# A change to a kernel

A Trainium2 kernel in raw Bass for eight cores. Each change is traced through the code before it is run; then its result is given, and at the end why.

## The inputs

From the reference program:

~~~python
kernel_name = 'mk_conv_seq_d1_conv_nhwc64_785c9d'
~~~

The reference program's inputs, by name, type and shape, before any split over the cores:

~~~text
x: float32 [2, 256, 64, 64]
L0_conv_spiral_eye: float32 [4096, 4096]
L0_conv_despiral_eye: float32 [4096, 4096]
L0_conv_despiral_r_eye: float32 [4096, 4096]
L0_conv_ln_gamma: float32 [256]
L0_conv_ln_beta: float32 [256]
L0_conv_m1_in_proj: float32 [256, 1024]
L0_conv_m1_conv_w: float32 [512, 4]
L0_conv_m1_conv_b: float32 [512]
L0_conv_m1_x_proj: float32 [512, 48]
L0_conv_m1_dt_w: float32 [16, 512]
L0_conv_m1_dt_b: float32 [512]
L0_conv_m1_A_log: float32 [512, 16]
L0_conv_m1_D: float32 [512]
L0_conv_m1_out_proj: float32 [512, 256]
L0_conv_m2_in_proj: float32 [256, 1024]
L0_conv_m2_conv_w: float32 [512, 4]
L0_conv_m2_conv_b: float32 [512]
L0_conv_m2_x_proj: float32 [512, 48]
L0_conv_m2_dt_w: float32 [16, 512]
L0_conv_m2_dt_b: float32 [512]
L0_conv_m2_A_log: float32 [512, 16]
L0_conv_m2_D: float32 [512]
L0_conv_m2_out_proj: float32 [512, 256]
L0_conv_conv_w: float32 [256, 512]
L0_conv_conv_b: float32 [256]
~~~

## The kernel

This version passes the check below. Parts that the changes do not touch are left out, as marked.

~~~python
from contextlib import ExitStack
import concourse.bass as bass
from concourse import mybir
F32 = mybir.dt.float32
BF16 = mybir.dt.bfloat16
I32 = mybir.dt.int32
ALU = mybir.AluOpType
ACT = mybir.ActivationFunctionType
CORES = 8
P = 128
BATCH, DIM, L = 2, 256, 4096
DIRS = 2
SHARES = CORES // BATCH
LO = L // SHARES
DIN, DS, DTR, TAPS = 512, 16, 16, 4
T = 512
NCH = L // T
KD = DIM // P
KI = DIN // P
NT = L // P
NTO = LO // P
NEYE = NT + DIRS * NTO
UNITS = DIRS * NCH
TC = T // P
PAD = TAPS - 1
EPS = 1e-5
SP_CLIP = 40.0
W = 2 * DS
LAG = 3
RING = 5
HALVES = 2
KH = KI // HALVES
PAIRS = DS // 2
STEPS_PER_UNIT = HALVES * PAIRS
BLOCKS = 4
B_RING, C_RING = 2, 4
X_RING = 8
PIECES = 4
PIECE = NT // PIECES
EYE_RING = 8
EARLY_TILES = 8
EARLY_RING = EYE_RING + 8
C_LAG = 3
SILU_AFTER = 5
FLAG_UNIT = UNITS - 1
STEPS = {0: [("x0", 1), ("x1", 1)], 1: [("x2", 1), ("x3", 1)], 2: [("c0", 1)], 3: [("c1", 1)], 4: [("c2", 1)], 5: [("c3", 1)],
         7: [("proj", 1)], 8: [("d0", 1), ("d1", 1)], 13: [("d2", 1), ("d3", 1)]}
MAKE = (2, 0, 9, 0)
GRAB = (0, 0, 1, 9)
SOFT_AT = {(8, 0): (0, 0), (8, 1): (0, 1), (8, 2): (1, 0), (8, 3): (1, 1), (9, 0): (2, 0), (9, 1): (2, 1),
           (13, 0): (0, 2), (13, 1): (0, 3), (13, 2): (1, 2), (13, 3): (1, 3), (14, 0): (2, 2), (14, 1): (2, 3)}
STEP_SIZES = {9: (0, 1), 14: (2, 3)}
SUMS_AT = {(10, 2): (0, 0, 0), (10, 3): (0, 0, 1), (2, 2): (-1, 1, 0), (2, 3): (-1, 1, 1)}
GATHER_UNITS = 6
def pool_two(n):
    return (1, 6, 11) if n < GATHER_UNITS else (1, 4, 7, 10, 13) if n < NCH else (1, 5, 9, 13)
def vector_blocks(g):
    n, s = divmod(g, STEPS_PER_UNIT)
    return BLOCKS - 2 if s in pool_two(n) else BLOCKS - 1
def find_steps():
    at = {EARLY_TILES: 1, EARLY_TILES + 1: 3, EARLY_TILES + 2: 5, EARLY_TILES + 3: 7}
    for i in range(EARLY_TILES + 4, NT):
        n, slot = divmod(i - EARLY_TILES - 2, 4)
        at[i] = n * STEPS_PER_UNIT + (3, 7, 11, 15)[slot]
    for i in range(NT, NEYE):
        n, half = divmod(i - NT, 2)
        at[i] = (n + GATHER_UNITS) * STEPS_PER_UNIT + (7, 15)[half]
    return at
FIND_AT = find_steps()
GATHER_LATER, MOMENTS_LATER, NORM_LATER = 2, 3, 4
TURN_AT = {i: (i // TC - 2) * STEPS_PER_UNIT + 12 for i in range(EARLY_TILES, NT)}
BUSY_TILES = EARLY_TILES + 4
REREAD_FROM = FIND_AT[NT - 1] + 4
class Piece:
    def __init__(self, i, h, find, count_step):
        self.i, self.h, self.find, self.count_step = i, h, find, count_step
        self.cell = PIECES * i + h
        self.need = FIND_AT[i] if find else count_step
def eye_stream():
    pieces = []
    for i in range(EARLY_TILES, NEYE):
        for h in range(PIECES):
            later = None
            if i >= NT:
                later = FIND_AT[i] + 1 + h
            elif i >= BUSY_TILES and h >= 2:
                later = FIND_AT[i] + (1 if h == 2 else 3)
# ... lines 88 to 95 left out
STREAM = eye_stream()
COUNT_ORDER = sorted((j for j, p in enumerate(STREAM) if p.count_step is not None), key=lambda j: STREAM[j].count_step)
COUNT_AT = {STREAM[j].count_step: j for j in COUNT_ORDER}
SEARCHED = {p.cell: j for j, p in enumerate(STREAM) if p.find}
COUNTED = {j: k + 1 for k, j in enumerate(COUNT_ORDER)}
RELOAD = 3
def reload_steps():
    at, last = {}, 0
    for j in range(EYE_RING, len(STREAM)):
        p = STREAM[j - EYE_RING]
        last = max(last, (p.need if p.count_step is None else p.count_step) + RELOAD)
        at.setdefault(last, []).append(j)
    return at
RELOAD_AT = reload_steps()
def early_turns(slot):
    return sum(p % EARLY_RING == slot for p in range(PIECES * EARLY_TILES))
def block_products(kind, n):
    return [(kind + str(j), n) for j in range(KI)]
OUTS = DIRS * NTO
LAST = UNITS - 1
SECOND_FROM = 4
def after_scan_products():
    at = {}
    for e in range(NTO):
        at.setdefault((NCH - 1 + e) * STEPS_PER_UNIT + 10, []).append(("a", e))
        at.setdefault((NCH - 1 + e) * STEPS_PER_UNIT + 12, []).append(("z", e))
        at.setdefault((NCH + e) * STEPS_PER_UNIT + 11, []).append(("y", e))
        at.setdefault((NCH + e) * STEPS_PER_UNIT + 12, []).insert(0, ("o", e))
    for i in range(NTO):
        at.setdefault(LAST * STEPS_PER_UNIT + SECOND_FROM + i, []).append(("a", NTO + i))
        at.setdefault(LAST * STEPS_PER_UNIT + SECOND_FROM + i + 1, []).insert(0, ("z", NTO + i))
    return at
POST_AT = after_scan_products()
Z_ROWS_AT = {(NCH - 1 + e) * STEPS_PER_UNIT + 8 if e < NTO else LAST * STEPS_PER_UNIT + SECOND_FROM + e - NTO - 1: e
             for e in range(OUTS)}
Y_ROWS_AT = {(NCH + e) * STEPS_PER_UNIT + 8: e for e in range(NTO)}
GATE_AT = {(NCH + e) * STEPS_PER_UNIT + 10: e for e in range(NTO)}
STORE_X_AT = {FIND_AT[i] + 8: i for i in range(EARLY_TILES, NT)}
STORE_Y_LOW, STORE_Y_HIGH, LOAD_X = 15, 7, 12
class Plan:
    def __init__(self, again):
        self.again = again
        first = (block_products("x", 0) + block_products("c", 0) + [("proj", 0)] + block_products("d", 0))
        if not again:
            first = ([("f", 0), ("f", 1), ("f", 2), ("n", 0), ("f", 3), ("n", 1), ("n", 2), ("n", 3)]
                     + block_products("x", 0) + [("f", 4), ("c0", 0), ("c1", 0), ("f", 5), ("c2", 0), ("c3", 0), ("n", 4),
                                                 ("proj", 0), ("n", 5), ("f", 6)] + block_products("d", 0)
                     + [("f", 7), ("n", 6), ("n", 7)])
        self.first = first
        self.products = first + [p for n in range(UNITS) for s in range(STEPS_PER_UNIT) for p in self.step(n, s)]
        self.index = {p: i for i, p in enumerate(self.products)}
    def step(self, n, s):
        g = n * STEPS_PER_UNIT + s
        mine = []
# ... lines 150 to 162 left out
    def __init__(self, arena):
        self.arena, self.at = arena, 0
    def take(self, n):
        a = self.arena[:, self.at:self.at + n]
        self.at += n
        assert self.at <= self.arena.shape[1], (self.at, self.arena.shape)
        return a
class Layout:
    def __init__(self, arena):
# ... lines 172 to 185 left out
        self.w_out = [c.take(KI * DIM).rearrange("p (k n) -> p k n", k=KI) for _ in range(DIRS)]
# ... lines 187 to 190 left out
        self.conv_diag = c.take(KI * TAPS * P).rearrange("p (k a n) -> p k a n", k=KI, a=TAPS)
        self.x_in_words = c.take(2 * KD * T)
        self.x_in = [self.x_in_words[:, b * KD * T:(b + 1) * KD * T].rearrange("p (k n) -> p k n", k=KD) for b in range(2)]
        self.x_pre = c.take(KI * (T + PAD)).rearrange("p (k n) -> p k n", k=KI)
        self.xs = [c.take(KI * T).rearrange("p (k n) -> p k n", k=KI) for _ in range(2)]
        self.y_tok = c.take(TC * KH * P).rearrange("p (q n) -> p q n", q=TC)
        self.delta_low = c.take(KH * T).rearrange("p (k n) -> p k n", k=KH)
        self.delta_high = [c.take(KH * T).rearrange("p (k n) -> p k n", k=KH) for _ in range(2)]
        self.u = c.take(KI * T).rearrange("p (k n) -> p k n", k=KI)
        self.b_bc = [c.take(2 * T) for _ in range(B_RING)]
        self.c_bc = [c.take(2 * T) for _ in range(C_RING)]
        self.proj = c.take(T)
        self.state = [c.take(DS * KI).rearrange("p (s k) -> p s k", s=DS) for _ in range(DIRS)]
        self.z_turned = c.take(KD * P).rearrange("p (k n) -> p k n", k=KD)
        self.z_first = c.take(DIN)
        late = c.take(NTO * DIM + 2 * DIN)
        self.got = late[:, 0:NTO * DIM].rearrange("p (i n) -> p i n", i=NTO)
        self.y_rows = late[:, NTO * DIM:NTO * DIM + DIN]
        self.y_turned = late[:, NTO * DIM + DIN:].rearrange("p (k n) -> p k n", k=KI)
        folds = Carve(late)
        self.op_t = [folds.take(KD * DIN).rearrange("p (k n) -> p k n", k=KD) for _ in range(DIRS)]
        self.cw_t = [folds.take(KD * DIM).rearrange("p (k n) -> p k n", k=KD) for _ in range(DIRS)]
        self.eye_words = c.take(EYE_RING * PIECE * P)
        hb_words = c.take(RING * KI * T)
        self.hb = [hb_words[:, i * KI * T:(i + 1) * KI * T].rearrange("p (k n) -> p k n", k=KI) for i in range(RING)]
        early = Carve(hb_words)
        pieces = [self.eye_words[:, i * PIECE * P:(i + 1) * PIECE * P] for i in range(EYE_RING)]
        self.eye = pieces + [early.take(PIECE * P) for _ in range(EARLY_RING - EYE_RING)]
        self.x_tok = c.take(X_RING * DIM).rearrange("p (i n) -> p i n", i=X_RING)
        self.offs = c.take(NEYE).bitcast(I32)
        self.vals, self.hit = c.take(NEYE), c.take(NEYE)
        self.zeros = c.take(NEYE * PIECES)
        self.index_tmp = c.take(2 * 3).rearrange("p (i k) -> p i k", i=2)
        self.stats = c.take(2 * 6).rearrange("p (i k) -> p i k", i=2)
        self.mv = c.take(X_RING * 2).rearrange("p (i k) -> p i k", i=X_RING)
        self.lnv, self.rstd, self.neg_mean, self.shift = (c.take(X_RING) for _ in range(4))
        self.misses = c.take(2 * DIRS)
        self.fault = c.take(DIRS)
        self.z_second = self.eye_words[:, 0:NTO * DIN].rearrange("p (i n) -> p i n", i=NTO)
        e = Carve(hb_words)
        self.last_rows = e.take(NTO * DIN).rearrange("p (i n) -> p i n", i=NTO)
        self.last_turned = e.take(NTO * DIN).rearrange("p (i k n) -> p i k n", i=NTO, k=KI)
        self.bias = e.take(DIM)
        self.out_sb = self.x_in_words.rearrange("p (i n) -> p i n", i=NTO)
class WeightLoads:
    def __init__(self, lay, sem, name):
        self.lay = lay
        self.x_ld, self.z_ld, self.proj_ld = sem(name + "w_x_ld"), sem(name + "w_z_ld"), sem(name + "w_proj_ld")
    def load_x(self, queue, t, d):
        queue.dma_start(self.lay.w_in[:, :, 0:DIN], t["in_proj"][d][:, :, 0:DIN]).then_inc(self.x_ld, 16)
    def load_z(self, queue, t, d):
        queue.dma_start(self.lay.w_in[:, :, DIN:], t["in_proj"][d][:, :, DIN:]).then_inc(self.z_ld, 16)
    def load_projections(self, queue, t, d):
        lay = self.lay
        queue.dma_start(lay.w_proj[:, :, 0:W], t["x_proj"][d][:, :, DTR:]).then_inc(self.proj_ld, 16)
        queue.dma_start(lay.w_proj[:, :, W:], t["x_proj"][d][:, :, 0:DTR]).then_inc(self.proj_ld, 16)
        queue.dma_start(lay.w_dt[W:W + DTR], t["dt_w"][d]).then_inc(self.proj_ld, 16)
def build(nc, t):
    with ExitStack() as ctx:
        def sem(name):
            return ctx.enter_context(nc.semaphore(name))
        def psum(name, shape):
            return ctx.enter_context(nc.psum_tensor(name, shape, F32))
        y_ps = psum("y_ps", [P, 2, T])
        da_ps = psum("da_ps", [P, BLOCKS, T])
        g_ps = psum("g_ps", [P, 2, T])
        words = 54 * 1024 - 512 + 300
        arena = ctx.enter_context(nc.sbuf_tensor("arena", [P, words], F32))
        xt_scr = nc.dram_tensor("xt_scr", (NCH, P, KD * T), F32).ap()
        xn_scr = nc.dram_tensor("xn_scr", (L, DIM), F32).ap()
        y_scr = nc.dram_tensor("y_scr", (DIRS * L, DIN), F32).ap()
        bc_scr = nc.dram_tensor("bc_scr", (UNITS, W, T), F32).ap()
        rows = ctx.enter_context(nc.sbuf_tensor("rows", [P, NEYE + NTO], I32))
        perm = ctx.enter_context(nc.sbuf_tensor("perm", [1, 2], I32))
        lay = Layout(arena)
# ... lines 266 to 269 left out
        again = scan_phase(nc, t, lay, y_ps, da_ps, g_ps, xt_scr, xn_scr, y_scr, bc_scr, rows, perm, perm_set, out_st, again_out, sem, True)
        rest = dense_epilogue(nc, t, arena, lay, y_ps, g_ps, xn_scr, y_scr, out_st, sem)
        def program(engine, part):
# ... lines 273 to 275 left out
            with engine.If(good == 0):
                engine.wait_ge(out_st, 16 * NTO)
                gathered = engine.value_load(perm[0:1, 0:1], min_val=0, max_val=1)
                with engine.If(gathered == 0):
                    dense[part](engine)
                    engine.wait_ge(dense_out, 16)
                    again[part](engine)
                    engine.wait_ge(again_out, 16 * HALVES * UNITS)
                rest[part](engine)
        with nc.Block() as block:
            @block.sync
            def _(sp):
                program(sp, "sync")
            @block.tensor
            def _(pe):
                program(pe, "tensor")
            @block.scalar
            def _(act):
                program(act, "scalar")
            @block.gpsimd
            def _(pool):
                program(pool, "gpsimd")
            @block.vector
            def _(dve):
                program(dve, "vector")
def dense_prologue(nc, t, arena, lay, y_ps, g_ps, xt_scr, xn_scr, dense_out, sem):
    c = Carve(arena[:, lay.free_at:])
    ident, gb, eps = lay.ident, lay.gb, lay.eps
# ... lines 304 to 315 left out
    def sync(sp):
        def store_tokens(i):
            sp.wait_ge(xn_done, i + 1)
            sp.dma_start(xn_scr[i * P:(i + 1) * P, :], xn[:, i % 2]).then_inc(xn_out[i % 2], 16)
        sp.dma_start(x_sb, t["x"]).then_inc(x_ld, 16)
        for i in range(NT):
# ... lines 322 to 326 left out
            if i >= TC and i % TC == 1:
                store = i // TC - 1
                sp.wait_ge(tr_used, KD * TC * (store + 1))
                sp.dma_start(xt_scr[store], xtf.rearrange("p h n -> p (h n)")).then_inc(xt_done, 16)
        store_tokens(NT - 2)
# ... lines 332 to 337 left out
        sp.dma_start(xn_scr[L - P:L, :], xn[:, (NT - 1) % 2]).then_inc(dense_out, 16)
    def tensor(pe):
        def normed_transposes(i):
            pe.wait_ge(xn_done, i + 1)
            if i:
                pe.wait_ge(tr_used, KD * i)
            for h in range(KD):
                m = nc.tensor.transpose(g_ps[:, 0, h * P:(h + 1) * P], xn[:, i % 2, h * P:(h + 1) * P], ident)
            m.then_inc(tr_done, 1)
# ... lines 347 to 357 left out
        normed_transposes(NT - 1)
    def vector(dve):
        for i in range(NT):
            dve.wait_ge(acc_done, i + 1)
            nc.vector.bn_stats(stats[:, i % 2], y_ps[:, i % 2, 0:DIM]).then_inc(stat_done, 1)
            dve.wait_ge(stat_done, i + 1)
            nc.vector.bn_aggr(mv[:, i % 2], stats[:, i % 2]).then_inc(mv_done, 1)
            dve.wait_ge(rstd_done, i + 1)
            dve.wait_ge(mv_done, i + 1)
# ... lines 367 to 371 left out
    def scalar(act):
        def take_transposes(i):
            ch, q = divmod(i, TC)
            act.wait_ge(tr_done, i + 1)
            if q == 0 and ch:
                act.wait_ge(xt_done, 16 * ch)
            for h in range(KD):
                nc.scalar.activation(xtf[:, h, q * P:(q + 1) * P], g_ps[:, 0, h * P:(h + 1) * P], ACT.Identity,
                                     bias=gb[:, KD + h:KD + h + 1], scale=gb[:, h:h + 1]).then_inc(tr_used, 1)
        nc.scalar.preload_act_table_set("natural_log_exp_and_others")
        for i in range(NT):
            act.wait_ge(mv_done, i + 1)
            nc.scalar.activation(lnv[:, i % 2:i % 2 + 1], mv[:, i % 2, 1:2], ACT.Ln, bias=eps).then_inc(ln_done, 1)
            act.wait_ge(ln_done, i + 1)
            nc.scalar.activation(rstd[:, i % 2:i % 2 + 1], lnv[:, i % 2:i % 2 + 1], ACT.Exp,
# ... lines 387 to 389 left out
        take_transposes(NT - 1)
    def gpsimd(pool):
        pass
    return {"sync": sync, "tensor": tensor, "scalar": scalar, "gpsimd": gpsimd, "vector": vector}
def scan_phase(nc, t, lay, y_ps, da_ps, g_ps, xt_scr, xn_scr, y_scr, bc_scr, rows, perm, perm_set, out_st, again_out, all_sems, again):
    name = "again_" if again else ""
    def sem(of):
        return all_sems(name + of)
    def once(of):
        return None if again else all_sems(of)
    plan = Plan(again)
# ... lines 401 to 424 left out
    bias_ld, biased, last_gated, last_made, last_taken, last_product, out_ready = (
        once("bias_ld"), once("biased"), once("last_gated"), once("last_made"), once("last_taken"), once("last_product"),
        once("out_ready"))
    made, taken, skipped = sem("made"), sem("taken"), sem("skipped")
# ... lines 429 to 432 left out
    saved, hc_vector, hc_pool, summed = sem("saved"), sem("hc_vector"), sem("hc_pool"), sem("summed")
    y_out, carried = sem("y_out"), sem("carried")
    y_st = again_out if again else sem("y_st")
    W_PROJ_LOADS = 16 * 3
    SOFTS = 3 * KI
    LAST0 = NCH - 1
    def took(kind, n):
        return index[kind, n] + 1
    def vector_times_c(g, b):
        return sum(vector_blocks(o) for o in range(g)) + min(b + 1, vector_blocks(g))
    def saves(g):
        return sum(2 if vector_blocks(o) == BLOCKS - 2 else 3 for o in range(g + 1))
    def delta_half(n, half):
        return lay.delta_high[n % 2] if half else lay.delta_low
    def delta(n, j):
        return delta_half(n, j // KH)[:, j % KH]
    def state_of(g, b):
        n, s = divmod(g, STEPS_PER_UNIT)
        half, pair = divmod(s, PAIRS)
        return state[n // NCH], 2 * pair + b // 2, KH * half + b % 2
    def rows_done(i):
        return 2 * (i + 1) + max(0, i + 1 - NT - NTO)
    def from_scratch(n):
        return again or n >= NCH
    def eye_source(p):
        i, h = divmod(p, PIECES)
        if i < NT:
            return t["spiral"][i][:, PIECE * h:PIECE * (h + 1), :]
        d, r = divmod(i - NT, NTO)
        half, h = divmod(h, PIECES // 2)
        return t["despiral"][r, 2 * d + half][:, PIECE * h:PIECE * (h + 1), :]
    def load_early(queue, p):
        slot = p % EARLY_RING
        if p >= EARLY_RING:
            queue.wait_ge(made, index["f", (p - EARLY_RING) // PIECES] + 1)
        queue.dma_start(lay.eye[slot].rearrange("p (b n) -> p b n", b=PIECE), eye_source(p)).then_inc(eye_ld[slot], 16)
    def load_piece(queue, j):
        slot, p = j % EYE_RING, STREAM[j]
        if j < EYE_RING:
            last = max(q for q in range(PIECES * EARLY_TILES) if q % EARLY_RING == slot)
            queue.wait_ge(made, index["f", last // PIECES] + 1)
        elif STREAM[j - EYE_RING].count_step is None:
            queue.wait_ge(made, index["f", STREAM[j - EYE_RING].i] + 1)
        else:
            queue.wait_ge(counted, COUNTED[j - EYE_RING])
        queue.dma_start(lay.eye[slot].rearrange("p (b n) -> p b n", b=PIECE), eye_source(p.cell)).then_inc(eye_ld[slot], 16)
    def piece_loads(j):
        return 16 * (early_turns(j % EYE_RING) + j // EYE_RING + 1)
    def sync_program(sp):
        def store_x(i):
            sp.wait_ge(xn_done, i + 1)
            sp.dma_start(xn_scr[i * P:(i + 1) * P, :], lay.x_tok[:, i % X_RING]).then_inc(xn_st[i % TC], 16)
        def store_y(n, half):
            sp.wait_ge(y_out, 2 * (HALVES * n + half + 1))
            cols = slice(KH * P * half, KH * P * (half + 1))
            sp.dma_start(y_scr[n * T:(n + 1) * T, cols].rearrange("(q p) c -> p q c", p=P), y_tok).then_inc(y_st, 16)
        def load_x_in(m):
            sp.wait_ge(made, took("x3", m - 2))
            if not again:
                sp.wait_ge(xt_out, 16 * NCH)
            sp.dma_start(x_in[m % 2], xt_scr[m if m < NCH else UNITS - 1 - m].rearrange("p (k n) -> p k n", k=KD)
                         ).then_inc(x_ld[m % 2], 16)
# ... lines 495 to 506 left out
            for p in range(3 * PIECES, 5 * PIECES):
                load_early(sp, p)
            weights.load_projections(sp, t, 0)
            for p in range(5 * PIECES, EARLY_TILES * PIECES):
                load_early(sp, p)
            for j in range(PIECES):
                load_piece(sp, j)
            weights.load_z(sp, t, 0)
            for d in range(DIRS):
                sp.dma_start(lay.op_t[d], t["out_proj"][d]).then_inc(fold_ld, 16)
                sp.dma_start(lay.cw_t[d], t["conv_w"][d]).then_inc(fold_ld, 16)
            for j in range(PIECES, EYE_RING):
                load_piece(sp, j)
            for i in range(TC):
                store_x(i)
        else:
            weights.load_x(sp, t, 0)
            weights.load_projections(sp, t, 0)
            for b in range(2):
                sp.dma_start(x_in[b], xt_scr[b].rearrange("p (k n) -> p k n", k=KD)).then_inc(x_ld[b], 16)
        def load_b(g):
            n, s = divmod(g, STEPS_PER_UNIT)
            first = 2 * (s % PAIRS)
            if s == 0:
                sp.wait_ge(bc_out, 16 * (n + 1))
            if g >= B_RING:
                sp.wait_ge(bu_ready, g - B_RING + 1)
            sp.dma_start(b_bc[g % B_RING], bc_scr[n, first:first + 2].rearrange("(o s) t -> o (s t)", o=1).to_broadcast([P, 2 * T])
                         ).then_inc(b_ld[g % B_RING], 16)
        def load_c(g):
            n, s = divmod(g, STEPS_PER_UNIT)
            first = DS + 2 * (s % PAIRS)
            if g >= C_RING:
                sp.wait_ge(hc_pool, g - C_RING + 1)
                sp.wait_ge(hc_vector, vector_times_c(g - C_RING, BLOCKS))
            sp.dma_start(c_bc[g % C_RING], bc_scr[n, first:first + 2].rearrange("(o s) t -> o (s t)", o=1)
                         .to_broadcast([P, 2 * T])).then_inc(c_ld[g % C_RING], 16)
        for g in range(UNITS * STEPS_PER_UNIT):
            load_b(g)
# ... lines 546 to 548 left out
                for j in RELOAD_AT.get(g, ()):
                    load_piece(sp, j)
                if g == 2:
                    for i in range(TC, EARLY_TILES):
                        store_x(i)
                if g in STORE_X_AT:
                    store_x(STORE_X_AT[g])
            n, s = divmod(g, STEPS_PER_UNIT)
            if s == STORE_Y_LOW:
                store_y(n, 0)
            if n and s == STORE_Y_HIGH:
                store_y(n - 1, 1)
            if s == LOAD_X and n + 2 < UNITS and from_scratch(n + 2):
                load_x_in(n + 2)
        load_c(UNITS * STEPS_PER_UNIT - 1)
        if not again:
            sp.wait_ge(summed, UNITS * STEPS_PER_UNIT)
            sp.dma_start(lay.bias, t["bias"].to_broadcast([P, DIM])).then_inc(bias_ld, 16)
        store_y(LAST, 1)
        if not again:
            for i in range(NTO):
                sp.wait_ge(out_ready, i + 1)
                sp.dma_start(t["out"][i * P:(i + 1) * P, :], lay.out_sb[:, i]).then_inc(out_st, 16)
            sp.wait_ge(out_st, 16 * NTO)
        else:
            sp.wait_ge(y_st, 16 * HALVES * UNITS)
    def tensor_program(pe):
        def make(kind, n):
            at = index[kind, n]
            bank = g_ps[:, at % 2]
            if at >= 2:
                pe.wait_ge(taken, at - 1)
                was, m = plan.products[at - 2]
# ... lines 582 to 617 left out
            elif kind == "z":
                pe.wait_ge(weights.z_ld, 16 * (n // NTO + 1))
                pe.wait_ge(taken, took("a", n))
                for k in range(KD):
                    m = nc.tensor.matmul(bank, lay.z_turned[:, k], lay.w_in[:, k, DIN:], start=(k == 0), stop=(k == KD - 1))
# ... lines 623 to 626 left out
            elif kind == "o":
                pe.wait_ge(taken, took("y", n))
                for k in range(KI):
                    m = nc.tensor.matmul(bank[:, 0:DIM], lay.y_turned[:, k], lay.w_out[0][:, k], start=(k == 0), stop=(k == KI - 1))
            elif kind[0] == "x":
                j = int(kind[1])
                if kind == "x0":
# ... lines 634 to 636 left out
                    else:
                        pe.wait_ge(taken, took("n", TC * n + TC - 1))
                    if n % NCH == 0:
                        pe.wait_ge(weights.x_ld, 16 * (n // NCH + 1))
# ... lines 641 to 644 left out
            elif kind[0] == "c":
# ... lines 646 to 649 left out
                if n % NCH:
                    pe.wait_ge(carried, n - n // NCH)
                pe.wait_ge(taken, took("x" + str(j), n))
                for a in range(TAPS):
                    m = nc.tensor.matmul(bank, lay.conv_diag[:, j, a], x_pre[:, j, a:a + T],
# ... lines 655 to 660 left out
            else:
                j = int(kind[1])
                if j == 0:
                    pe.wait_ge(taken, took("proj", n))
                m = nc.tensor.matmul(bank, lay.w_dt[W:W + DTR, j * P:(j + 1) * P], proj[W:W + DTR], start=True, stop=True)
            m.then_inc(made, 1)
        def sums_at(q, k):
            return y_ps[:, q // 2, (q % 2 * KH + k) * P:(q % 2 * KH + k + 1) * P]
        def sum_block(g, b):
            if b < vector_blocks(g):
                pe.wait_ge(hc_vector, vector_times_c(g, b))
            elif b == vector_blocks(g):
                pe.wait_ge(hc_pool, g + 1)
            last = g % PAIRS == PAIRS - 1 and b // KH == 1
            for q in range(TC):
                m = nc.tensor.matmul(sums_at(q, b % KH), hb[g % RING][:, b, q * P:(q + 1) * P], ident,
                                     is_transpose=True, start=False, stop=last, skip_group_check=True)
            if b == BLOCKS - 1:
                m.then_inc(summed, 1)
        def skips(n, half):
            if n == 0 and half == 0:
                pe.wait_ge(cleared, 1)
            pe.wait_ge(silu_x_done, n + 1)
            for q in range(TC):
                if n or half:
                    pe.wait_ge(y_out, 2 * (HALVES * n + half - 1) + q // 2 + 1)
                for k in range(KH):
                    at = KH * half + k
                    m = nc.tensor.matmul(sums_at(q, k), xs[n % 2][:, at, q * P:(q + 1) * P], lay.skip_diag[n // NCH][:, at],
                                         start=(k == 0 and q % 2 == 0), stop=False, skip_group_check=True)
            m.then_inc(skipped, 1)
# ... lines 692 to 695 left out
                todo = plan.step(n, s)
                g = n * STEPS_PER_UNIT + s
                for b in range(BLOCKS):
                    for _ in range(MAKE[b]):
                        if todo:
                            make(*todo.pop(0))
                    if s % PAIRS == LAG and b == 0:
                        skips(n, s // PAIRS)
                    if g >= LAG:
                        sum_block(g - LAG, b)
                assert not todo
        for g in range(UNITS * STEPS_PER_UNIT - LAG, UNITS * STEPS_PER_UNIT):
            for b in range(BLOCKS):
                sum_block(g, b)
        if not again:
            for i in range(NTO + 1):
                if i < NTO:
                    pe.wait_ge(last_gated, i + 1)
                    if i >= BLOCKS:
                        pe.wait_ge(last_taken, i - BLOCKS + 1)
                    for k in range(KI):
                        m = nc.tensor.transpose(da_ps[:, i % BLOCKS, k * P:(k + 1) * P], lay.last_rows[:, i, k * P:(k + 1) * P], ident)
                    m.then_inc(last_made, 1)
                if i:
                    e = i - 1
                    pe.wait_ge(last_taken, e + 1)
                    if e >= 2:
                        pe.wait_ge(out_ready, e - 1)
                    else:
                        pe.wait_ge(y_out, 2 * HALVES * UNITS)
                    for k in range(KI):
                        m = nc.tensor.matmul(y_ps[:, e % 2, 0:DIM], lay.last_turned[:, e, k], lay.w_out[1][:, k],
                                             start=(k == 0), stop=(k == KI - 1))
                    m.then_inc(last_product, 1)
    def scalar_program(act):
        def take(kind, n):
            at = index[kind, n]
            bank = g_ps[:, at % 2]
            if kind[0] == "x" and n % NCH:
                act.wait_ge(carried, n - n // NCH)
            if kind == "c0" and n >= 2:
                act.wait_ge(u_ready, HALVES * (n - 1))
                act.wait_ge(skipped, HALVES * (n - 1))
            if kind == "a" and n:
                act.wait_ge(made, took("z", n - 1))
            if kind == "z" and 0 < n < NTO:
                act.wait_ge(gated, n)
            if kind == "z" and n >= NTO:
                act.wait_ge(counted, NEYE * PIECES)
            if kind == "y" and n:
                act.wait_ge(made, took("o", n - 1))
            if kind == "proj" and n:
                act.wait_ge(bc_out, 16 * n)
            if kind == "n" and n % TC == 0 and n >= 2 * TC:
                act.wait_ge(xt_out, 16 * (n // TC - 1))
                act.wait_ge(made, took("x3", n // TC - 2))
            act.wait_ge(made, at + 1)
            if kind == "f":
                tmp = lay.index_tmp[:, n % 2]
                if n >= 2:
                    act.wait_ge(rows_ready, rows_done(n - 2))
                nc.scalar.activation(tmp[:, 0:1], bank[:, 0:1], ACT.Identity, scale=-1.0, bias=lay.top).then_inc(index_done, 1)
                act.wait_ge(index_done, 2 * n + 1)
                nc.scalar.activation(tmp[:, 1:2], bank[:, 1:2], ACT.Relu, scale=-1.0, bias=tmp[:, 0:1]).then_inc(taken, 1)
                act.wait_ge(taken, at + 1)
                nc.scalar.activation(tmp[:, 2:3], tmp[:, 1:2], ACT.Relu, scale=-1.0, bias=lay.top).then_inc(index_done, 1)
                act.wait_ge(index_done, 2 * n + 2)
                of = lay.base[1 if n >= NT + NTO else 0]
                nc.scalar.activation(rows[:, n:n + 1], tmp[:, 2:3], ACT.Identity, bias=of).then_inc(rows_ready, 1)
                nc.scalar.activation(lay.offs[:, n:n + 1], tmp[:, 2:3], ACT.Identity, bias=lay.lane).then_inc(rows_ready, 1)
                if n >= NT + NTO:
                    at = n - NT - NTO + NEYE
# ... lines 768 to 800 left out
            else:
                j = int(kind[1])
                if n and j < KH:
                    act.wait_ge(u_ready, HALVES * (n - 1) + 1)
                    act.wait_ge(da_ready, BLOCKS * (STEPS_PER_UNIT * (n - 1) + PAIRS))
                elif n >= 2:
                    act.wait_ge(u_ready, HALVES * (n - 1))
                a = nc.scalar.activation(delta(n, j), bank, ACT.Relu, scale=-1.0,
                                         bias=lay.clip_dt[n // NCH][:, j:j + 1])
            a.then_inc(taken, 1)
        def after(kind, n):
            if kind == "proj":
                act.wait_ge(taken, took("proj", n))
                act.dma_start(bc_scr[n], proj[0:W]).then_inc(bc_out, 16)
            elif kind == "n" and n % TC == TC - 1:
                act.wait_ge(taken, took("n", n))
                m = n // TC
                act.dma_start(xt_scr[m], x_in[m % 2].rearrange("p k n -> p (k n)")).then_inc(xt_out, 16)
# ... lines 819 to 824 left out
        def count(j):
            p, piece = STREAM[j], lay.eye[j % EYE_RING]
            if p.find:
                act.wait_ge(made, took("f", p.i))
            act.wait_ge(eye_ld[j % EYE_RING], piece_loads(j))
            nc.scalar.activation(piece, piece, ACT.Exp, scale=-3e38,
                                 accum_out=lay.zeros[:, p.cell:p.cell + 1]).then_inc(counted, 1)
        def normalise(i):
            at = slice(i % X_RING, i % X_RING + 1)
            act.wait_ge(mv_done, i + 1)
            if i >= X_RING:
                act.wait_ge(xn_done, i - X_RING + 1)
            nc.scalar.activation(lay.lnv[:, at], lay.mv[:, i % X_RING, 1:2], ACT.Ln, bias=lay.eps).then_inc(ln_done, 1)
            nc.scalar.activation(lay.neg_mean[:, at], lay.mv[:, i % X_RING, 0:1], ACT.Copy, scale=-1.0).then_inc(neg_done, 1)
            act.wait_ge(ln_done, i + 1)
# ... lines 840 to 844 left out
            nc.scalar.activation(lay.x_tok[:, i % X_RING], lay.x_tok[:, i % X_RING], ACT.Identity, scale=lay.rstd[:, at],
                                 bias=lay.shift[:, at]).then_inc(xn_done, 1)
        def save_banks(g, b, blocks):
            where, st, k = state_of(g, b)
            act.wait_ge(hc_vector, vector_times_c(g, b + blocks - 1))
            nc.scalar.activation(where[:, st, k:k + blocks], da_ps[:, b:b + blocks, T - 1], ACT.Copy).then_inc(saved, 1)
        def save_buffers(g, b):
            where, st, k = state_of(g, b)
            blocks = BLOCKS - b
            act.wait_ge(scanned, BLOCKS * (g + 1))
            nc.scalar.activation(where[:, st, k:k + blocks], hb[g % RING][:, b:, T - 1], ACT.Copy).then_inc(saved, 1)
        def save_low(g):
            save_banks(g, 0, 2)
        def save_high(g):
            save_buffers(g, vector_blocks(g))
            if vector_blocks(g) == BLOCKS - 1:
                save_banks(g, 2, 1)
        def take_sums(n, half, i):
            act.wait_ge(summed, n * STEPS_PER_UNIT + PAIRS * (half + 1))
            if i == 0 and n + half:
                act.wait_ge(y_st, 16 * (HALVES * n + half))
            nc.scalar.activation(y_tok[:, 2 * i:2 * i + 2].rearrange("p q n -> p (q n)"), y_ps[:, i],
                                 ACT.Copy).then_inc(y_out, 1)
        def silu_x(n):
            act.wait_ge(taken, took("c3", n))
            nc.scalar.activation(xs[n % 2], xs[n % 2], ACT.Silu).then_inc(silu_x_done, 1)
        def silu_z(e):
            act.wait_ge(taken, took("z", e))
            nc.scalar.activation(lay.z_first, lay.z_first, ACT.Silu).then_inc(silu_z_done, 1)
        def softplus(f, j, n):
            block = delta(n, j)
            if f == 1:
                act.wait_ge(taken, took("d" + str(j), n))
                nc.scalar.activation(block, block, ACT.Exp, scale=-1.0, bias=lay.clip).then_inc(soft, 1)
            else:
                act.wait_ge(soft, 2 * (KI * n + j // 2 * 2) + j % 2 + 1)
                nc.scalar.activation(block, block, ACT.Ln, bias=1.0).then_inc(soft, 1)
        def taps_on_diagonals(d):
            for k in range(KI):
                for a in range(TAPS):
                    m = nc.scalar.activation(lay.conv_diag[:, k, a], ident, ACT.Copy, scale=conv_w[d][:, k, a:a + 1])
            m.then_inc(diag_ready, 1)
        def softplus_pair(n, j):
            for of in (j, j + 1):
                take("d" + str(of), n)
                after("d" + str(of), n)
            for f in (1, 2):
                for of in (j, j + 1):
                    softplus(f, of, n)
# ... lines 894 to 1021 left out
        if not again:
            act.wait_ge(taken, took("z", OUTS - 1))
            nc.scalar.activation(lay.z_second, lay.z_second, ACT.Silu).then_inc(silu_z_done, 1)
            for i in range(NTO):
# ... lines 1026 to 1028 left out
    def gpsimd_program(pool):
        def times_c(g):
            first = vector_blocks(g)
            h = hb[g % RING][:, first:]
            pool.wait_ge(saved, saves(g))
            pool.wait_ge(c_ld[g % C_RING], 16 * (g // C_RING + 1))
            nc.gpsimd.tensor_tensor(h, h, c_bc[g % C_RING][:, T:].unsqueeze(1).to_broadcast([P, BLOCKS - first, T]),
                                    ALU.mult).then_inc(hc_pool, 1)
        def times_step(n, half):
            blocks = slice(KH * half, KH * (half + 1))
            pool.wait_ge(silu_x_done, n + 1)
            pool.wait_ge(delta_ready, KI * n + KH * (half + 1))
            if n:
                pool.wait_ge(bu_ready, (n - 1) * STEPS_PER_UNIT + PAIRS * (half + 1))
            nc.gpsimd.tensor_tensor(u[:, blocks], delta_half(n, half), xs[n % 2][:, blocks], ALU.mult).then_inc(u_ready, 1)
        def gather_z(e):
            i = NT + e
            at = i if e < NTO else NEYE + e - NTO
            pool.wait_ge(rows_ready, rows_done(i))
            for slot in range(TC):
                pool.wait_ge(xn_st[slot], 16 * (NT // TC))
            pool.wait_ge(made, took("n", i - X_RING) if e < X_RING else took("a", e - X_RING))
            pool.indirect_dma_start(lay.x_tok[:, e % X_RING], None, xn_scr,
                                    bass.IndirectOffsetOnAxis(ap=rows[:, at:at + 1], axis=0)).then_inc(rows_got[e % X_RING], 16)
        def gather_y(e):
            pool.wait_ge(y_st, 16 * HALVES * NCH)
            pool.wait_ge(rows_ready, rows_done(NT + e))
            if e:
                pool.wait_ge(made, took("y", e - 1))
            pool.indirect_dma_start(lay.y_rows, None, y_scr[0:L],
                                    bass.IndirectOffsetOnAxis(ap=rows[:, NT + e:NT + e + 1], axis=0)).then_inc(y_got, 16)
        def gate(e):
            pool.wait_ge(y_got, 16 * (e + 1))
            pool.wait_ge(silu_z_done, e + 1)
            nc.gpsimd.tensor_tensor(lay.y_rows, lay.y_rows, lay.z_first, ALU.mult).then_inc(gated, 1)
        def gather_x(i):
            pool.wait_ge(rows_ready, rows_done(i))
            if i >= X_RING:
                pool.wait_ge(made, took("n", i - X_RING))
                pool.wait_ge(xn_st[i % TC], 16 * (i // TC))
            pool.indirect_dma_start(lay.x_tok[:, i % X_RING], None, t["x_tok"],
                                    bass.IndirectOffsetOnAxis(ap=rows[:, i:i + 1], axis=0)).then_inc(rows_got[i % X_RING], 16)
        def gather_value(i):
            pool.wait_ge(rows_ready, rows_done(i))
            pool.indirect_dma_start(lay.vals[:, i:i + 1], None, t["eyes"].rearrange("i p (l o) -> (i p l) o", o=1),
                                    bass.IndirectOffsetOnAxis(ap=lay.offs[:, i:i + 1], axis=0),
                                    element_offset=i * P * L).then_inc(value_got, 16)
        if not again:
# ... lines 1077 to 1079 left out
            gather_x(EARLY_TILES - 1)
            pool.wait_ge(made, took("f", EARLY_TILES - 1))
        else:
            times_step(0, 0)
        for n in range(UNITS):
            for s in range(STEPS_PER_UNIT):
                g = n * STEPS_PER_UNIT + s
                half = s // PAIRS
                pool.wait_ge(u_ready, HALVES * n + half + 1)
                pool.wait_ge(b_ld[g % B_RING], 16 * (g // B_RING + 1))
                if g >= RING:
                    pool.wait_ge(summed, g - RING + 1)
                both = u[:, KH * half:KH * (half + 1)].unsqueeze(1).to_broadcast([P, 2, KH, T])
                rows_b = b_bc[g % B_RING].rearrange("p (s t) -> p s t", s=2).unsqueeze(2).to_broadcast([P, 2, KH, T])
# ... lines 1094 to 1101 left out
                if not again:
# ... lines 1103 to 1110 left out
                            if i < NT:
                                gather_x(i)
                            gather_value(i)
                    if GATHER_UNITS * STEPS_PER_UNIT <= g < GATHER_UNITS * STEPS_PER_UNIT + EARLY_TILES:
                        gather_value(g - GATHER_UNITS * STEPS_PER_UNIT)
                    if n == FLAG_UNIT and s == 2:
                        pool.wait_ge(value_got, 16 * NEYE)
                        nc.gpsimd.tensor_scalar(lay.hit, lay.vals, 1.0, None, ALU.is_equal).then_inc(hit_ready, 1)
                    if n == FLAG_UNIT and s == 10:
                        pool.wait_ge(taken, took("flag", 0))
                        pool.wait_ge(fault_done, 1)
                        nc.gpsimd.tensor_scalar(perm[:, 0:2], lay.fault[0:1], 0.0, None, ALU.is_equal).then_inc(perm_set, 1)
        for g in range(UNITS * STEPS_PER_UNIT - C_LAG, UNITS * STEPS_PER_UNIT):
            times_c(g)
        if not again:
            pool.wait_ge(y_st, 16 * HALVES * UNITS)
            for i in range(NTO):
                at = NT + NTO + i
                pool.indirect_dma_start(lay.last_rows[:, i], None, y_scr,
                                        bass.IndirectOffsetOnAxis(ap=rows[:, at:at + 1], axis=0)).then_inc(rows_got[i % X_RING], 16)
            pool.wait_ge(bias_ld, 16)
            pool.wait_ge(taken, took("o", NTO - 1))
            nc.gpsimd.tensor_tensor(lay.got, lay.got, lay.bias.unsqueeze(1).to_broadcast([P, NTO, DIM]), ALU.add
                                    ).then_inc(biased, 1)
    def vector_program(dve):
        def step_sizes(n, j, at):
            bank = g_ps[:, at % 2]
            dve.wait_ge(soft, 2 * (KI * n + j // 2 * 2) + 2 + j % 2 + 1)
            nc.vector.scalar_tensor_tensor(delta(n, j), bank, dt_b[n // NCH][:, j:j + 1], delta(n, j),
                                           ALU.add, ALU.max).then_inc(delta_ready, 1)
        def moments(i):
            dve.wait_ge(rows_got[i % X_RING], 16 * (i // X_RING + 1))
            if i >= 2:
                dve.wait_ge(mv_done, i - 1)
            nc.vector.bn_stats(lay.stats[:, i % 2], lay.x_tok[:, i % X_RING]).then_inc(stat_done, 1)
            dve.wait_ge(stat_done, i + 1)
            if i >= X_RING:
                dve.wait_ge(xn_done, i - X_RING + 1)
            nc.vector.bn_aggr(lay.mv[:, i % X_RING], lay.stats[:, i % 2]).then_inc(mv_done, 1)
        def scan(g, b):
            where, st, k = state_of(g, b)
            if b == 0:
                dve.wait_ge(bu_ready, g + 1)
                if g >= STEPS_PER_UNIT:
                    dve.wait_ge(saved, saves(g - STEPS_PER_UNIT))
            dve.wait_ge(da_ready, BLOCKS * g + b + 1)
            h = da_ps[:, b] if b < vector_blocks(g) else hb[g % RING][:, b]
            nc.vector.tensor_tensor_scan(h, da_ps[:, b], hb[g % RING][:, b], where[:, st, k:k + 1],
                                         ALU.mult, ALU.add).then_inc(scanned, 1)
        def times_c(g, b):
            dve.wait_ge(c_ld[g % C_RING], 16 * (g // C_RING + 1))
            dve.wait_ge(scanned, BLOCKS * g + b + 1)
            nc.vector.tensor_tensor(hb[g % RING][:, b], da_ps[:, b], c_bc[g % C_RING][:, b // 2 * T:(b // 2 + 1) * T],
                                    ALU.mult).then_inc(hc_vector, 1)
        nc.vector.memset(x_pre[:, :, 0:PAD], 0.0).then_inc(pad_clear, 1)
        for d in range(DIRS):
            m = nc.vector.memset(state[d], 0.0)
# ... lines 1168 to 1189 left out
        for n in range(UNITS):
            front = n + 1 < UNITS
            for s in range(STEPS_PER_UNIT):
# ... lines 1193 to 1204 left out
                if n == LAST0 - 1 and s == SILU_AFTER + 1:
                    dve.wait_ge(made, took("c3", LAST0))
                    nc.vector.memset(x_pre[:, :, 0:PAD], 0.0).then_inc(pad_clear, 1)
                if not again:
                    for i in range(EARLY_TILES, NT):
                        if FIND_AT[i] + MOMENTS_LATER == g:
                            moments(i)
        if not again:
            dve.wait_ge(silu_z_done, NTO + 1)
            for i in range(NTO):
                dve.wait_ge(rows_got[i % X_RING], 16 * ((NT + OUTS + i) // X_RING + 1))
                nc.vector.tensor_tensor(lay.last_rows[:, i], lay.last_rows[:, i], lay.z_second[:, i], ALU.mult
                                        ).then_inc(last_gated, 1)
            dve.wait_ge(biased, 1)
            for i in range(NTO):
                dve.wait_ge(last_product, i + 1)
                nc.vector.tensor_tensor(lay.out_sb[:, i], y_ps[:, i % 2, 0:DIM], lay.got[:, i], ALU.add).then_inc(out_ready, 1)
    return {"sync": sync_program, "tensor": tensor_program, "scalar": scalar_program, "gpsimd": gpsimd_program,
            "vector": vector_program}
def dense_epilogue(nc, t, arena, lay, y_ps, g_ps, xn_scr, y_scr, out_st, sem):
    ident, gb = lay.ident, lay.gb
    c = Carve(arena[:, lay.free_at:])
    w_z = [c.take(KD * DIN).rearrange("p (k n) -> p k n", k=KD) for _ in range(DIRS)]
    x_sb = c.take(DIM)
    x_turned = c.take(KD * P).rearrange("p (k n) -> p k n", k=KD)
    z_sb, y_sb = c.take(DIN), c.take(DIN)
    y_turned = c.take(KI * P).rearrange("p (k n) -> p k n", k=KI)
    bias, out_sb = c.take(DIM), c.take(NTO * DIM).rearrange("p (i n) -> p i n", i=NTO)
    res_sb = c.take(DIRS * NT * DIM).rearrange("p (j n) -> p j n", j=DIRS * NT)
    NB = 4
    d_sb = c.take(NB * NT * P // 2).rearrange("p (i j n) -> p i j n", i=NB, j=NT // 2)
    fixed_ld, x_ld, y_ld, y_gated = sem("rest_fixed_ld"), sem("rest_x_ld"), sem("rest_y_ld"), sem("rest_y_gated")
    made, taken = sem("rest_made"), sem("rest_taken")
    d_ld, d_used, out_ready = [sem(f"d_ld{i}") for i in range(NB)], sem("d_used"), sem("rest_out_ready")
    X, Z, Y, O = 1, 2, 3, 4
    def upto(j, product):
        return 4 * j + product
    def sync(sp):
        sp.dma_start(bias, t["bias"].to_broadcast([P, DIM])).then_inc(fixed_ld, 16)
        for d in range(DIRS):
            sp.dma_start(w_z[d], t["in_proj"][d][:, :, DIN:]).then_inc(fixed_ld, 16)
# ... lines 1246 to 1257 left out
        for i in range(NTO):
            sp.wait_ge(out_ready, i + 1)
            sp.dma_start(t["out"][i * P:(i + 1) * P, :], out_sb[:, i]).then_inc(out_st, 16)
        sp.wait_ge(out_st, 2 * 16 * NTO)
    def tensor(pe):
        pe.wait_ge(fixed_ld, 16 * (DIRS + 1))
        for j in range(DIRS * NT):
# ... lines 1265 to 1292 left out
        for i in range(NTO):
            if i >= 2:
                pe.wait_ge(out_ready, i - 1)
            for h in range(NB):
                pe.wait_ge(d_ld[h], 16 * (i + 1))
# ... lines 1298 to 1302 left out
    def scalar(act):
        for j in range(DIRS * NT):
# ... lines 1305 to 1312 left out
            if j:
                act.wait_ge(y_gated, j)
            nc.scalar.activation(z_sb, g_ps[:, 1], ACT.Silu).then_inc(taken, 1)
            act.wait_ge(made, upto(j, Y))
            if j:
                act.wait_ge(made, upto(j - 1, O))
            nc.scalar.activation(y_turned.rearrange("p k n -> p (k n)"), y_ps[:, 0], ACT.Copy).then_inc(taken, 1)
            act.wait_ge(made, upto(j, O))
            nc.scalar.activation(res_sb[:, j], y_ps[:, 1, 0:DIM], ACT.Copy).then_inc(taken, 1)
    def vector(dve):
        for j in range(DIRS * NT):
            dve.wait_ge(y_ld, 16 * (j + 1))
            dve.wait_ge(taken, upto(j, Z))
            nc.vector.tensor_tensor(y_sb, y_sb, z_sb, ALU.mult).then_inc(y_gated, 1)
        dve.wait_ge(fixed_ld, 16 * (DIRS + 1))
        for i in range(NTO):
            dve.wait_ge(d_used, NB * (i + 1))
            nc.vector.tensor_tensor(out_sb[:, i], g_ps[:, i % 2, 0:DIM], bias, ALU.add).then_inc(out_ready, 1)
    def gpsimd(pool):
        pass
    return {"sync": sync, "tensor": tensor, "scalar": scalar, "gpsimd": gpsimd, "vector": vector}
def kernel(**inputs):
# ... lines 1335 to 1337 left out
    def blocks(a):
        return a.reshape(-1, P, a.shape[-1]).transpose(1, 0, 2)
    def both(f):
        return np.ascontiguousarray(np.stack([f("m1"), f("m2")]))
# ... lines 1342 to 1347 left out
    consts = np.concatenate([np.tile(np.array(fixed, np.float32), (P, 1)), L * lane[:, None], places.reshape(P, -1)], 1)
# ... lines 1349 to 1381 left out
    for k, a in cores[0].items():
        aps[k] = nc.dram_tensor(k + "_dram", a.shape, mybir.dt.from_np(a.dtype), kind="ExternalInput").ap()
    aps["out"] = nc.dram_tensor("out_dram", (LO, DIM), F32, kind="ExternalOutput").ap()
# ... lines 1385 to 1390 left out
~~~

## The check

Each version is built for the chip and then run in the instruction-level simulator with its race detector on. The run must end, and the outputs must be finite and agree with the reference within bounds. A version can fail by a data race, a semaphore race, a deadlock, NaN or inf, wrong values, a read of memory that it has not written, or a refusal by the build. The simulator fills memory that was never written with NaN and refuses most reads of bytes that still belong to an earlier tile. The race detector takes semaphore waits and drains, with what follows from them, as order. Queue order serves between TensorE's matmuls and transposes, except in the row-tile case below; on another engine it does not order a compute instruction's write after an earlier compute instruction's read, whatever the distance. It also counts as data races, when nothing orders them, two engines on one PSUM bank and 32-partition quadrant, reads included; two matmuls from different row tiles of one tiling mode into one bank and quadrant; and two Pool instructions in which different Q7 cores both read or both write the same 16 partitions, the cores being counted from each operand's start partition. A wait on an engine's compute instruction covers its earlier compute instructions. Most reads of SBUF or PSUM bytes last written under another tensor's name are refused, padding included.

## Change 1, to the kernel above

~~~diff
--- before.py
+++ after.py
@@ -39,6 +39,7 @@
 PIECE = NT // PIECES
 EYE_RING = 8
 EARLY_TILES = 8
+BUSY_TILES = EARLY_TILES + 4
 EARLY_RING = EYE_RING + 8
 C_LAG = 3
 SILU_AFTER = 5
@@ -58,8 +59,8 @@
     n, s = divmod(g, STEPS_PER_UNIT)
     return BLOCKS - 2 if s in pool_two(n) else BLOCKS - 1
 def find_steps():
-    at = {EARLY_TILES: 1, EARLY_TILES + 1: 3, EARLY_TILES + 2: 5, EARLY_TILES + 3: 7}
-    for i in range(EARLY_TILES + 4, NT):
+    at = {EARLY_TILES + k: 1 + 3 * k for k in range(6)}
+    for i in range(EARLY_TILES + 6, NT):
         n, slot = divmod(i - EARLY_TILES - 2, 4)
         at[i] = n * STEPS_PER_UNIT + (3, 7, 11, 15)[slot]
     for i in range(NT, NEYE):
@@ -68,8 +69,7 @@
     return at
 FIND_AT = find_steps()
 GATHER_LATER, MOMENTS_LATER, NORM_LATER = 2, 3, 4
-TURN_AT = {i: (i // TC - 2) * STEPS_PER_UNIT + 12 for i in range(EARLY_TILES, NT)}
-BUSY_TILES = EARLY_TILES + 4
+TURN_AT = {i: (i // TC - 2) * STEPS_PER_UNIT + (15 if i < BUSY_TILES else 12) for i in range(EARLY_TILES, NT)}
 REREAD_FROM = FIND_AT[NT - 1] + 4
 class Piece:
     def __init__(self, i, h, find, count_step):
@@ -203,6 +203,7 @@
         self.state = [c.take(DS * KI).rearrange("p (s k) -> p s k", s=DS) for _ in range(DIRS)]
         self.z_turned = c.take(KD * P).rearrange("p (k n) -> p k n", k=KD)
         self.z_first = c.take(DIN)
+        self.bias = c.take(DIM)
         late = c.take(NTO * DIM + 2 * DIN)
         self.got = late[:, 0:NTO * DIM].rearrange("p (i n) -> p i n", i=NTO)
         self.y_rows = late[:, NTO * DIM:NTO * DIM + DIN]
@@ -230,7 +231,6 @@
         e = Carve(hb_words)
         self.last_rows = e.take(NTO * DIN).rearrange("p (i n) -> p i n", i=NTO)
         self.last_turned = e.take(NTO * DIN).rearrange("p (i k n) -> p i k n", i=NTO, k=KI)
-        self.bias = e.take(DIM)
         self.out_sb = self.x_in_words.rearrange("p (i n) -> p i n", i=NTO)
 class WeightLoads:
     def __init__(self, lay, sem, name):
@@ -452,6 +452,8 @@
         return state[n // NCH], 2 * pair + b // 2, KH * half + b % 2
     def rows_done(i):
         return 2 * (i + 1) + max(0, i + 1 - NT - NTO)
+    def last_bank(i):
+        return (g_ps if i % 4 >= 2 else y_ps)[:, i % 2, 0:DIM]
     def from_scratch(n):
         return again or n >= NCH
     def eye_source(p):
@@ -519,6 +521,7 @@
                 load_piece(sp, j)
             for i in range(TC):
                 store_x(i)
+            sp.dma_start(lay.bias, t["bias"].to_broadcast([P, DIM])).then_inc(bias_ld, 16)
         else:
             weights.load_x(sp, t, 0)
             weights.load_projections(sp, t, 0)
@@ -561,9 +564,6 @@
             if s == LOAD_X and n + 2 < UNITS and from_scratch(n + 2):
                 load_x_in(n + 2)
         load_c(UNITS * STEPS_PER_UNIT - 1)
-        if not again:
-            sp.wait_ge(summed, UNITS * STEPS_PER_UNIT)
-            sp.dma_start(lay.bias, t["bias"].to_broadcast([P, DIM])).then_inc(bias_ld, 16)
         store_y(LAST, 1)
         if not again:
             for i in range(NTO):
@@ -708,6 +708,8 @@
             for b in range(BLOCKS):
                 sum_block(g, b)
         if not again:
+            pe.wait_ge(y_out, 2 * HALVES * UNITS)
+            pe.wait_ge(taken, len(plan.products))
             for i in range(NTO + 1):
                 if i < NTO:
                     pe.wait_ge(last_gated, i + 1)
@@ -719,12 +721,10 @@
                 if i:
                     e = i - 1
                     pe.wait_ge(last_taken, e + 1)
-                    if e >= 2:
-                        pe.wait_ge(out_ready, e - 1)
-                    else:
-                        pe.wait_ge(y_out, 2 * HALVES * UNITS)
+                    if e >= 4:
+                        pe.wait_ge(out_ready, e - 3)
                     for k in range(KI):
-                        m = nc.tensor.matmul(y_ps[:, e % 2, 0:DIM], lay.last_turned[:, e, k], lay.w_out[1][:, k],
+                        m = nc.tensor.matmul(last_bank(e), lay.last_turned[:, e, k], lay.w_out[1][:, k],
                                              start=(k == 0), stop=(k == KI - 1))
                     m.then_inc(last_product, 1)
     def scalar_program(act):
@@ -1123,15 +1123,15 @@
         for g in range(UNITS * STEPS_PER_UNIT - C_LAG, UNITS * STEPS_PER_UNIT):
             times_c(g)
         if not again:
+            pool.wait_ge(bias_ld, 16)
+            pool.wait_ge(taken, took("o", NTO - 1))
+            nc.gpsimd.tensor_tensor(lay.got, lay.got, lay.bias.unsqueeze(1).to_broadcast([P, NTO, DIM]), ALU.add
+                                    ).then_inc(biased, 1)
             pool.wait_ge(y_st, 16 * HALVES * UNITS)
             for i in range(NTO):
                 at = NT + NTO + i
                 pool.indirect_dma_start(lay.last_rows[:, i], None, y_scr,
                                         bass.IndirectOffsetOnAxis(ap=rows[:, at:at + 1], axis=0)).then_inc(rows_got[i % X_RING], 16)
-            pool.wait_ge(bias_ld, 16)
-            pool.wait_ge(taken, took("o", NTO - 1))
-            nc.gpsimd.tensor_tensor(lay.got, lay.got, lay.bias.unsqueeze(1).to_broadcast([P, NTO, DIM]), ALU.add
-                                    ).then_inc(biased, 1)
     def vector_program(dve):
         def step_sizes(n, j, at):
             bank = g_ps[:, at % 2]
@@ -1218,7 +1218,7 @@
             dve.wait_ge(biased, 1)
             for i in range(NTO):
                 dve.wait_ge(last_product, i + 1)
-                nc.vector.tensor_tensor(lay.out_sb[:, i], y_ps[:, i % 2, 0:DIM], lay.got[:, i], ALU.add).then_inc(out_ready, 1)
+                nc.vector.tensor_tensor(lay.out_sb[:, i], last_bank(i), lay.got[:, i], ALU.add).then_inc(out_ready, 1)
     return {"sync": sync_program, "tensor": tensor_program, "scalar": scalar_program, "gpsimd": gpsimd_program,
             "vector": vector_program}
 def dense_epilogue(nc, t, arena, lay, y_ps, g_ps, xn_scr, y_scr, out_st, sem):
~~~

### Trace

1. The diff, hunk by hunk.
- `BUSY_TILES` (12) is moved up.
- `find_steps` changes tiles 9 to 13; products `("f", i)` move, and with them eye pieces, gathers, moments, stores and reloads.
- `TURN_AT` moves tiles 8 to 11 from step 12 to step 15.
- `lay.bias` leaves `hb_words` for its own 256 words.
- `last_bank` is a new helper over `g_ps` and `y_ps`.
- The bias load moves to the start of `sync_program`, and its old wait on `summed` goes.
- The PE tail gets waits on `y_out` and `taken`, and rotates over four banks.
- The Pool tail adds the bias before the last gathers.
- The DVE tail reads `last_bank(i)`.

2. Bias storage. Growth is 256 words, 1 KiB per partition. Part of `Layout.__init__` is left out, so the total cannot be formed. `Carve.take` asserts on the arena, and no overflow can be shown. The writer is the `bias_ld` DMA; the only reader, the Pool add, waits `bias_ld, 16`. The region is now shared with nothing inside the scan layout, so dropping the `summed` wait loses no needed order.

3. Pool tail. `lay.got` is written by the takes of `o`, and `pool.wait_ge(taken, took("o", NTO - 1))` covers all eight. The operands are SBUF, legal for Pool. The gathers into `last_rows` still follow `y_st` 16·2·16, which follows the last `y_out`, hence the last `summed`. The old `hb` readers are therefore finished. This closes.

4. PE tail. e=0,1 use `y_ps` banks 0,1; e=2,3 use `g_ps` banks 0,1; e=4 returns to `y_ps` bank 0 after `out_ready >= 1`; e=7 uses `g_ps` bank 1 after `out_ready >= 4`, which is output 3. Can e=2 meet a late reader of `g_ps`? `pe.wait_ge(taken, len(plan.products))` covers the scalar reads. `step_sizes` reads for the last unit were many products earlier, before its scans, whose results lead to the `y_out` total. DVE uses the same helper after `last_product`. Neither new wait depends on a later PE instruction. This closes.

5. Find steps with numbers. The new formula gives 8:1, 9:4, 10:7, 11:10, 12:13, 13:16. The rest is unchanged: 14 gives (1,0), step 19; 15 gives 23. The old values were 1, 3, 5, 7, 11, 15. `NORM_LATER` is 4, so tile 11 is normalised at 14, before its turn at 15; tile 15 at 27, before its turn at 28. x0 of unit 2 at step 16 comes after `n` 11. `MAKE` allows eleven products in a step and `GRAB` ten, so four turns fit at step 15.

6. Gathers and stores. Tile 12 is gathered at 15 and needs `xn_st[0] >= 48`, whose third store is tile 8 at 1+8=9. Tile 13 at 18 needs tile 9's store at 12. Tile 15 at 25 needs tile 11's store at 18. No cycle there. Later counts of tile 12 fall at 14 and 16, of 13 at 17 and 19, of 14 at 20 and 22: no key of `COUNT_AT` is shared among these. Part of `eye_stream` is left out.

7. Which find steps now meet the `STEPS` products? Step 1 (x2, x3 with f8) met before. Step 4 meets c2, step 7 proj, step 16 (s=0) x0, x1. Step 13 meets `13: [("d2", 1), ("d3", 1)]`. In the old table no find ever landed at s=8 or s=13: slots were 1, 3, 5, 7, 11, 15. Is s=13 special?

8. The d products hold their banks longer. `step_sizes` reads `bank = g_ps[:, at % 2]` on DVE after `dve.wait_ge(soft, 2 * (KI * n + j // 2 * 2) + 2 + j % 2 + 1)`. For the d2/d3 pair that is the first Ln of four increments. `SOFT_AT` puts the takes at (13,0), (13,1), the Exps at (13,2), (13,3), and the Lns `(14, 0): (2, 2), (14, 1): (2, 3)`. `STEP_SIZES` puts the DVE reads at 14. So both `g_ps` banks stay in use from scalar step 13 into scalar step 14.

9. Suppose the order in step 13 is d2, d3, f12. f12 lies at d2's index plus 2, the same bank. `make` looks at `was, m = plan.products[at - 2]`; the lines after it are left out, but d2's bank is free only after `delta_ready` from `step_sizes`. That needs Ln on d2, issued by scalar at step 14. The scalar must take f12 in step 13, as `GRAB = (0, 0, 1, 9)` serves at b=2 or 3, and `take` does `act.wait_ge(made, at + 1)`. The circle is: scalar at 13 waits for made f12; PE waits for `delta_ready` of d2; DVE waits for `soft` from Ln; the Ln stands behind the scalar's wait on an in-order queue. Nothing breaks it.

10. Suppose instead f12, d2, d3. Scalar takes d2 at (13,0), before any grab, since `GRAB[0]` and `GRAB[1]` are 0. The `taken` increment of d2 then stands for f12's, and PE's `pe.wait_ge(taken, at - 1)` for d3 passes while f12's bank is unread; d3 overwrites it. That would be another fault rather than a hang. `step` and the scalar loop are left out, so the order is not printed. `MAKE[0] = 2` matches the at most two timed products per `STEPS` entry, with `MAKE[2] = 9` for the rest, and the d takes at (13,0) and (13,1) fit those being made at b=0. This favours step 9.

11. Do other collisions hurt? c2, proj and x products are released by a plain take, in product order, so f9, f10 and f13 only queue. f11 at step 10 follows the sizes at 9. The turns at 15 follow the sizes at 14. Only s=13 is bad.

12. Forecast: the tail and bias moves look closed; the riskiest of them, `g_ps` in `last_bank`, is closed by the wait on `taken`. The fault is f12 at step 13, in unit 0, met long before the tail. With the likely order of d2, d3, f12 it stops scalar, PE and DVE on every schedule. The left-out lines leave some doubt, but a deadlock is expected.

Verdict before the run: it deadlocks (chance of passing: 22 in 100).

### Result

The version deadlocked.

~~~text
DeadlockException: Deadlock detected!
simulate(): machine quiescent with 7 timeline(s) still parked — deadlock:
  Core 0: PE waits for DVE, DVE waits for ACT, ACT waits for PE.
  The program has branches, so an instruction said to be still to come may never run.
  Core 0: PE is stuck at I-4757 (EventSemaphore, just before kernel.py:597): delta_ready (Sem185) is 6 and must be >= 7. DVE I-40001 (TensorScalarPtr, kernel.py:1139) would add 1, but comes 14 instructions after I-39979, where DVE is stuck; 57 more instructions would add to it.
  Core 0: DVE is stuck at I-39979 (TensorScalarPtr, kernel.py:1158): da_ready (Sem188) is 55 and must be >= 56. ACT I-22809 (Activation, kernel.py:970) would add 1, but comes 6 instructions after I-22799, where ACT is stuck; 968 more instructions would add to it.
  Core 0: ACT is stuck at I-22799 (EventSemaphore, just before kernel.py:757): made (Sem173) is 54 and must be >= 55. PE I-4792 (Matmult, kernel.py:597) would add 1, but comes 32 instructions after I-4757, where PE is stuck; 290 more instructions would add to it.
  Core 0: SP is stuck at I-263 (DMACopy, kernel.py:480): made (Sem173) is 54 and must be >= 55. PE I-4792 (Matmult, kernel.py:597) would add 1, but comes 32 instructions after I-4757, where PE is stuck; 290 more instructions would add to it.
  Core 0: PL is stuck at I-35359 (TensorTensor, kernel.py:1094): summed (Sem193) is 10 and must be >= 11. PE I-4802 (Matmult, kernel.py:676) would add 1, but comes 40 instructions after I-4757, where PE is stuck; 245 more instructions would add to it.
~~~

## Trying a fix

Step 9 found this circle, in the order d2, d3, f12. `delta_ready` must reach 7, the next unit's d2 (4 + 2 + 1). DVE's `da_ready` 56 is step 13, block 3 (4·13 + 4). ACT's `made` 55 is likely f12. Step 12 avoids the held banks.

~~~diff
--- before.py
+++ after.py
@@ -61,4 +61,5 @@
 def find_steps():
     at = {EARLY_TILES + k: 1 + 3 * k for k in range(6)}
+    at[BUSY_TILES] = 12
     for i in range(EARLY_TILES + 6, NT):
         n, slot = divmod(i - EARLY_TILES - 2, 4)
~~~

With f12 made and taken at step 12, d2 and d3 hold the banks at 13 with no find behind them. Reloads for tile 12 fall at 10; its later counts at 13 and 15 meet none of 17, 19, 20, 22. Its gather at 14 needs the store at 9. No storage is added. The left-out parts of `eye_stream` and `step`, and the untried four-bank tail, which the hang hid, remain the risk. Chance of passing: 83 in 100.

The patched version passed the check.

The run confirms that f12 at step 12 ends the hang and that the bias moves and the four-bank tail pass with it; no hunk was tested alone, and the patched version was not run on a chip. The patch cures the circle. It gives up the even spacing: f12 comes two steps after f11, four before f13. Step 11, the old place, is likely another. That `made` 55 is f12 was called likely, `step` being left out.

## Why change 1 failed

A product two after d2 or d3 needs `step_sizes` to have read the bank, and ACT issues the Ln behind that read only in the next step. So it must not be one that ACT takes before that Ln. This follows from `SOFT_AT`, `STEP_SIZES` and `act.wait_ge(made, at + 1)`. Before the change f12 stood at step 11, and no search shared a step with d2 and d3.

A chip would hang too (not run): the waits are real, and the Trainium skill's page on debugging hangs names unsatisfiable semaphore waits as a cause.

The trace in hindsight. The forecast was right, and steps 7 to 9 decided it. The result settles step 10's doubt: PE waits for d2's release before the search product, so the order is d2, d3, f12. The patched version bears out step 11, that no other step was bad, and the closed tail of steps 3, 4 and 12.

One link of step 9 is not the one that stopped DVE, "DVE waits for `soft` from Ln". DVE never got that far: it waits in a scan of step 13, ahead of `step_sizes`, for a `da_ready` that ACT would add behind its own wait. The Ln also stands behind ACT's wait.

Steps 9 and 10 rested on left-out lines of `step`, `make` and the scalar loop, as they said. The absolute product index behind `made` 55 cannot be rebuilt from the printed lines.

To carry over. When a product is moved to another step of a schedule whose products alternate between two PSUM banks, check who releases the bank two products earlier and in which step. If that release needs work which the same engine issues only after taking the moved product, the engines wait in a circle.
